# Reordering of the layer-3 attention schedule: sigmoid scores, evacuations, weighting passes, and transposes against matmuls

A Trainium2 kernel in raw Bass, reviewed for correctness before it was run.

## The reference

~~~python
import numpy as np
import jax
import jax.numpy as jnp
def _softmax(x, axis=-1):
    return jax.nn.softmax(x, axis=axis)
def _gelu(x):
    return jax.nn.gelu(x, approximate=True)
def _silu(x):
    return jax.nn.silu(x)
def _sigmoid(x):
    return jax.nn.sigmoid(x)
def _layernorm(x, axis=-1, eps=1e-5):
    m = jnp.mean(x, axis=axis, keepdims=True)
    v = jnp.var(x, axis=axis, keepdims=True)
    return (x - m) / jnp.sqrt(v + eps)
def _scatter_add(tgt, idx, src, axis=0):
    return tgt.at[idx].add(src)
def _segment_sum(src, seg, n):
    return jax.ops.segment_sum(src, seg, n)
kernel_name = 'mk_adj_resnorm_d4_adj_512_d500e2'
def setup_inputs(seed: int = 0):
    np.random.seed(seed)
    _w = jnp.asarray
    def _rec_inputs():
        import jax
        import jax.numpy as jnp
        _gk = jax.random.key(seed)
        x = -0.0005207 + 1.001 * jax.random.normal(jax.random.fold_in(_gk, 1), (2708, 512), jnp.float32)
        _w = (1.0 + jnp.arange(2708, dtype=jnp.float32)) ** -0.5
        _w = _w / _w.mean()
        _pij = jnp.clip(0.00590842 * _w[:, None] * _w[None, :], 0.0, 1.0)
        _a = jax.random.uniform(jax.random.fold_in(_gk, 2), (2708, 2708)) < _pij
        _a = jnp.logical_or(_a, jnp.swapaxes(_a, -1, -2))
        _a = jnp.logical_or(_a, jnp.eye(2708, dtype=bool))
        _af = _a.astype(jnp.float32)
        _af = _af * jax.random.uniform(jax.random.fold_in(_gk, 3), (2708, 2708), jnp.float32, 0.05, 5.41998)
        adj = _af
        return x, adj
    x, adj = _rec_inputs()
    def _L0_gnn_setup():
        import jax, jax.numpy as jnp
        import numpy as np
        N, DIN, F, H = (4096, 512, 64, 8)
        EPS = float(np.finfo(np.float64).eps)
        key = jax.random.key(seed)
        ks = jax.random.split(key, 6)
        scale_k = (6.0 / (DIN + F)) ** 0.5
        scale_a = (6.0 / (F + 1)) ** 0.5
        return {'x': jax.random.normal(ks[0], (N, DIN), jnp.float32), 'adj': jax.random.normal(ks[1], (N, N), jnp.float32), 'kernels': jax.random.uniform(ks[2], (H, DIN, F), jnp.float32, -scale_k, scale_k), 'attn_self': jax.random.uniform(ks[3], (H, F), jnp.float32, -scale_a, scale_a), 'attn_neigh': jax.random.uniform(ks[4], (H, F), jnp.float32, -scale_a, scale_a), 'biases': jnp.zeros((H, F), jnp.float32)}
    _L0_gnn_all = _L0_gnn_setup()
    _L0_gnn_in = {k: v for k, v in _L0_gnn_all.items() if k in ('kernels', 'attn_self', 'attn_neigh', 'biases', )}
    del _L0_gnn_all
    def _L1_gnn_setup():
        import jax, jax.numpy as jnp
        import numpy as np
        N = 8192
        D_IN = 512
        HEADS = 8
        DPH = 512 // HEADS
        EDGE_P = 0.01
        key = jax.random.key(seed)
        k1, k2, k3 = jax.random.split(key, 3)
        H = jax.random.normal(k1, (N, D_IN), dtype=jnp.float32)
        adj = (jax.random.uniform(k2, (N, N)) < EDGE_P).astype(jnp.float32)
        limit = float(np.sqrt(6.0 / (D_IN + DPH)))
        W = jax.random.uniform(k3, (HEADS, D_IN, DPH), jnp.float32, -limit, limit)
        b = jnp.zeros((HEADS, DPH), jnp.float32)
        return {'H': H, 'adj': adj, 'W': W, 'b': b}
    _L1_gnn_all = _L1_gnn_setup()
    _L1_gnn_in = {k: v for k, v in _L1_gnn_all.items() if k in ('W', 'b', )}
    del _L1_gnn_all
    def _L2_gnn_setup():
        import jax, jax.numpy as jnp
        import numpy as np
        IN_C, HID_C = (512, 512)
        ALPHA = 0.2
        N = 8192
        NEG_BIG = -9000000000000000.0
        key = jax.random.key(seed)
        k1, k2, k3, k4, k5, k6, k7 = jax.random.split(key, 7)
        h = jax.random.normal(k1, (N, IN_C), dtype=jnp.float32)
        adj = jax.random.randint(k2, (N, N), 0, 2).astype(jnp.float32)
        gain = np.sqrt(2.0 / (1.0 + ALPHA ** 2))
        lim_W = gain * np.sqrt(6.0 / (2 * IN_C + HID_C))
        W = jax.random.uniform(k3, (2 * IN_C, HID_C), jnp.float32, -lim_W, lim_W)
        lim_a = np.sqrt(1.0 / HID_C)
        a_w = jax.random.uniform(k4, (HID_C,), jnp.float32, -lim_a, lim_a)
        a_b = jax.random.uniform(k5, (), jnp.float32, -lim_a, lim_a)
        lim_fc = np.sqrt(1.0 / IN_C)
        fc_w = jax.random.uniform(k6, (IN_C, HID_C), jnp.float32, -lim_fc, lim_fc)
        fc_b = jax.random.uniform(k7, (HID_C,), jnp.float32, -lim_fc, lim_fc)
        return {'h': h, 'adj': adj, 'W': W, 'a_w': a_w, 'a_b': a_b, 'fc_w': fc_w, 'fc_b': fc_b}
    _L2_gnn_all = _L2_gnn_setup()
    _L2_gnn_in = {k: v for k, v in _L2_gnn_all.items() if k in ('W', 'a_w', 'a_b', 'fc_w', 'fc_b', )}
    del _L2_gnn_all
    def _L3_gnn_setup():
        import jax, jax.numpy as jnp
        import numpy as np
        N, F, H = (3072, 512, 4)
        D = F // H
        ALPHA = 0.5
        EPS = 1e-06
        def _batchnorm(x, gamma, beta):
            m = jnp.mean(x, axis=0)
            v = jnp.var(x, axis=0)
            return (x - m) * jax.lax.rsqrt(v + EPS) * gamma + beta
        def _masked_softmax(scores, mask):
            s = jnp.where(mask, scores, -jnp.inf)
            att = jax.nn.softmax(s, axis=-1)
            return jnp.where(mask, att, 0.0)
        def _mlp_block(x, Wm, bm, g, b):
            h = jax.nn.elu(x @ Wm.T + bm) + x
            return _batchnorm(h, g, b)
        key = jax.random.key(seed)
        ks = jax.random.split(key, 12)
        X = jax.random.normal(ks[0], (N, F), dtype=jnp.float32)
        eye = jnp.eye(N, dtype=jnp.float32)
        local = (jax.random.uniform(ks[1], (N, N)) < 32.0 / N).astype(jnp.float32)
        local = jnp.clip(local + eye, 0.0, 1.0)
        longr = (jax.random.uniform(ks[2], (N, N)) < 16.0 / N).astype(jnp.float32)
        longr = jnp.clip(longr + eye, 0.0, 1.0)
        W = jax.random.normal(ks[3], (H, D, D), dtype=jnp.float32) * 0.1
        V = jax.random.normal(ks[4], (H, 2, D, 1), dtype=jnp.float32) * 0.1
        return {'X': X, 'local_pattern': local, 'long_range_pattern': longr, 'W': W, 'V': V, 'enc_bn_gamma': jnp.ones((F,), jnp.float32), 'enc_bn_beta': jnp.zeros((F,), jnp.float32), 'enc_mlp_W': jax.random.normal(ks[5], (F, F), dtype=jnp.float32) * 0.02, 'enc_mlp_b': jnp.zeros((F,), jnp.float32), 'enc_mlp_bn_gamma': jnp.ones((F,), jnp.float32), 'enc_mlp_bn_beta': jnp.zeros((F,), jnp.float32), 'dec_mlp_W': jax.random.normal(ks[6], (F, F), dtype=jnp.float32) * 0.02, 'dec_mlp_b': jnp.zeros((F,), jnp.float32), 'dec_mlp_bn_gamma': jnp.ones((F,), jnp.float32), 'dec_mlp_bn_beta': jnp.zeros((F,), jnp.float32)}
    _L3_gnn_all = _L3_gnn_setup()
    _L3_gnn_in = {k: v for k, v in _L3_gnn_all.items() if k in ('W', 'V', 'enc_bn_gamma', 'enc_bn_beta', 'enc_mlp_W', 'enc_mlp_b', 'enc_mlp_bn_gamma', 'enc_mlp_bn_beta', 'dec_mlp_W', 'dec_mlp_b', 'dec_mlp_bn_gamma', 'dec_mlp_bn_beta', )}
    del _L3_gnn_all
    return {
        "x": x,
        "adj": adj,
        "L0_gnn_kernels": _L0_gnn_in["kernels"],
        "L0_gnn_attn_self": _L0_gnn_in["attn_self"],
        "L0_gnn_attn_neigh": _L0_gnn_in["attn_neigh"],
        "L0_gnn_biases": _L0_gnn_in["biases"],
        "L1_gnn_W": _L1_gnn_in["W"],
        "L1_gnn_b": _L1_gnn_in["b"],
        "L2_gnn_W": _L2_gnn_in["W"],
        "L2_gnn_a_w": _L2_gnn_in["a_w"],
        "L2_gnn_a_b": _L2_gnn_in["a_b"],
        "L2_gnn_fc_w": _L2_gnn_in["fc_w"],
        "L2_gnn_fc_b": _L2_gnn_in["fc_b"],
        "L3_gnn_W": _L3_gnn_in["W"],
        "L3_gnn_V": _L3_gnn_in["V"],
        "L3_gnn_enc_bn_gamma": _L3_gnn_in["enc_bn_gamma"],
        "L3_gnn_enc_bn_beta": _L3_gnn_in["enc_bn_beta"],
        "L3_gnn_enc_mlp_W": _L3_gnn_in["enc_mlp_W"],
        "L3_gnn_enc_mlp_b": _L3_gnn_in["enc_mlp_b"],
        "L3_gnn_enc_mlp_bn_gamma": _L3_gnn_in["enc_mlp_bn_gamma"],
        "L3_gnn_enc_mlp_bn_beta": _L3_gnn_in["enc_mlp_bn_beta"],
        "L3_gnn_dec_mlp_W": _L3_gnn_in["dec_mlp_W"],
        "L3_gnn_dec_mlp_b": _L3_gnn_in["dec_mlp_b"],
        "L3_gnn_dec_mlp_bn_gamma": _L3_gnn_in["dec_mlp_bn_gamma"],
        "L3_gnn_dec_mlp_bn_beta": _L3_gnn_in["dec_mlp_bn_beta"],
    }
def reference(x, adj, L0_gnn_kernels, L0_gnn_attn_self, L0_gnn_attn_neigh, L0_gnn_biases, L1_gnn_W, L1_gnn_b, L2_gnn_W, L2_gnn_a_w, L2_gnn_a_b, L2_gnn_fc_w, L2_gnn_fc_b, L3_gnn_W, L3_gnn_V, L3_gnn_enc_bn_gamma, L3_gnn_enc_bn_beta, L3_gnn_enc_mlp_W, L3_gnn_enc_mlp_b, L3_gnn_enc_mlp_bn_gamma, L3_gnn_enc_mlp_bn_beta, L3_gnn_dec_mlp_W, L3_gnn_dec_mlp_b, L3_gnn_dec_mlp_bn_gamma, L3_gnn_dec_mlp_bn_beta):
    import jax
    import jax.numpy as jnp
    def _L0_gnn_ref(x, adj, kernels, attn_self, attn_neigh, biases):
        import jax, jax.numpy as jnp
        import numpy as np
        N, DIN, F, H = (4096, 512, 64, 8)
        EPS = float(np.finfo(np.float64).eps)
        mask = (adj > 0).astype(x.dtype)
        outs = []
        for h in range(kernels.shape[0]):
            feats = x @ kernels[h]
            a_s = feats @ attn_self[h]
            a_n = feats @ attn_neigh[h]
            diff = a_s[:, None] - a_n[None, :]
            dense = jnp.exp(-(diff * diff)) * mask
            dense = dense / (dense.sum(axis=1, keepdims=True) + EPS)
            outs.append(dense @ feats + biases[h])
        out = jnp.concatenate(outs, axis=-1)
        return jax.nn.relu(out)
    def _L1_gnn_ref(H, adj, W, b):
        import jax, jax.numpy as jnp
        import numpy as np
        N = 8192
        D_IN = 512
        HEADS = 8
        DPH = 512 // HEADS
        EDGE_P = 0.01
        H_ = jnp.einsum('nd,hde->hne', H, W)
        out = jnp.einsum('nm,hme->hne', adj, H_) + b[:, None, :]
        return jnp.transpose(out, (1, 0, 2)).reshape(H.shape[0], HEADS * DPH)
    def _L2_gnn_ref(h, adj, W, a_w, a_b, fc_w, fc_b):
        import jax, jax.numpy as jnp
        import numpy as np
        IN_C, HID_C = (512, 512)
        ALPHA = 0.2
        N = 8192
        NEG_BIG = -9000000000000000.0
        Wh1 = h @ W[:IN_C]
        Wh2 = h @ W[IN_C:]
        s1 = Wh1 @ a_w
        s2 = Wh2 @ a_w
        e = s1[:, None] + s2[None, :] + a_b
        e = jnp.where(e >= 0, e, ALPHA * e)
        e = jnp.where(adj > 0, e, NEG_BIG)
        att = jax.nn.softmax(e, axis=1)
        return att @ (h @ fc_w + fc_b)
    def _L3_gnn_ref(X, local_pattern, long_range_pattern, W, V, enc_bn_gamma, enc_bn_beta, enc_mlp_W, enc_mlp_b, enc_mlp_bn_gamma, enc_mlp_bn_beta, dec_mlp_W, dec_mlp_b, dec_mlp_bn_gamma, dec_mlp_bn_beta):
        import jax, jax.numpy as jnp
        import numpy as np
        N, F, H = (3072, 512, 4)
        D = F // H
        ALPHA = 0.5
        EPS = 1e-06
        def _batchnorm(x, gamma, beta):
            m = jnp.mean(x, axis=0)
            v = jnp.var(x, axis=0)
            return (x - m) * jax.lax.rsqrt(v + EPS) * gamma + beta
        def _masked_softmax(scores, mask):
            s = jnp.where(mask, scores, -jnp.inf)
            att = jax.nn.softmax(s, axis=-1)
            return jnp.where(mask, att, 0.0)
        def _mlp_block(x, Wm, bm, g, b):
            h = jax.nn.elu(x @ Wm.T + bm) + x
            return _batchnorm(h, g, b)
        n = X.shape[0]
        Xh = X.reshape(n, H, D).transpose(1, 0, 2)
        Xw = jnp.einsum('hnd,hde->hne', Xh, W)
        f1 = jnp.einsum('hnd,hd->hn', Xw, V[:, 0, :, 0])
        f2 = jnp.einsum('hnd,hd->hn', Xw, V[:, 1, :, 0])
        sig = jax.nn.sigmoid(f1[:, :, None] + f2[:, None, :])
        lmask = (local_pattern != 0)[None]
        gmask = (long_range_pattern != 0)[None]
        local_att = _masked_softmax(local_pattern[None] * sig, lmask)
        long_att = _masked_softmax(long_range_pattern[None] * sig, gmask)
        att = ALPHA * long_att + (1.0 - ALPHA) * local_att
        Xa = jnp.einsum('hij,hjd->hid', att, Xw)
        Xc = Xa.transpose(1, 0, 2).reshape(n, F)
        Xn = _batchnorm(Xc, enc_bn_gamma, enc_bn_beta)
        emb = _mlp_block(Xn, enc_mlp_W, enc_mlp_b, enc_mlp_bn_gamma, enc_mlp_bn_beta)
        Yh = emb.reshape(n, H, D).transpose(1, 0, 2)
        Y = jnp.einsum('hij,hjd->hid', att, Yh)
        Y = jnp.einsum('hnd,hed->hne', Y, W)
        Yc = Y.transpose(1, 0, 2).reshape(n, F)
        Yc = jax.nn.elu(Yc)
        out = _mlp_block(Yc, dec_mlp_W, dec_mlp_b, dec_mlp_bn_gamma, dec_mlp_bn_beta)
        return out
    x = _layernorm(x + _L0_gnn_ref(x, adj, L0_gnn_kernels, L0_gnn_attn_self, L0_gnn_attn_neigh, L0_gnn_biases), axis=-1)
    x = _layernorm(x + _L1_gnn_ref(x, adj, L1_gnn_W, L1_gnn_b), axis=-1)
    x = _layernorm(x + _L2_gnn_ref(x, adj, L2_gnn_W, L2_gnn_a_w, L2_gnn_a_b, L2_gnn_fc_w, L2_gnn_fc_b), axis=-1)
    x = _layernorm(x + _L3_gnn_ref(x, adj, adj, L3_gnn_W, L3_gnn_V, L3_gnn_enc_bn_gamma, L3_gnn_enc_bn_beta, L3_gnn_enc_mlp_W, L3_gnn_enc_mlp_b, L3_gnn_enc_mlp_bn_gamma, L3_gnn_enc_mlp_bn_beta, L3_gnn_dec_mlp_W, L3_gnn_dec_mlp_b, L3_gnn_dec_mlp_bn_gamma, L3_gnn_dec_mlp_bn_beta), axis=-1)
    return x
_drawn_inputs = setup_inputs
def setup_inputs(seed=0):
    import zlib
    import numpy as np
    out = dict(_drawn_inputs(seed))
    spreads = {'L0_gnn_biases': (0.0, 0.1),
     'L1_gnn_b': (0.0, 0.8),
     'L3_gnn_enc_bn_gamma': (1.0, 0.2),
     'L3_gnn_enc_bn_beta': (0.0, 2.0),
     'L3_gnn_enc_mlp_b': (0.0, 0.8),
     'L3_gnn_enc_mlp_bn_gamma': (1.0, 0.2),
     'L3_gnn_enc_mlp_bn_beta': (0.0, 0.336),
     'L3_gnn_dec_mlp_b': (0.0, 0.646),
     'L3_gnn_dec_mlp_bn_gamma': (1.0, 0.2),
     'L3_gnn_dec_mlp_bn_beta': (0.0, 0.1)}
    factors = {'L2_gnn_fc_b': 2.922}
    for name, (base, spread) in spreads.items():
        noise = np.random.default_rng([zlib.crc32(name.encode()), seed]).standard_normal(out[name].shape)
        drawn = base * np.exp(spread * noise) if base else spread * noise
        out[name] = jnp.asarray(drawn.astype(out[name].dtype))
    for name, factor in factors.items():
        out[name] = (out[name] * factor).astype(out[name].dtype)
    return out
~~~

## The kernel before

This version passed the check below.

Parts that the change does not touch are left out, as marked.

~~~python
import concourse.bass as bass
from concourse import mybir
from contextlib import ExitStack
FP32 = mybir.dt.float32
F32R = mybir.dt.float32r
U8 = mybir.dt.uint8
ALU = mybir.AluOpType
ACT = mybir.ActivationFunctionType
AX = mybir.AxisListType
N = 2708
D = 512
T = 22
P = 128
NP = T * P
TAIL = N - (T - 1) * P
PAIRS = T // 2
KT = D // 128
H0, F0 = 8, 64
FW = F0 + 1
H3, D3 = 4, 128
CH = 2
CT = T // CH
CW = CT * P
TA = 6
GROUPS = [(a, min(a + 4, T)) for a in range(0, T, 4)]
NG = len(GROUPS)
EPS0 = 2.220446049250313e-16
LN_EPS = 1e-5
BN_EPS = 1e-6
HT = T // 2
FAR = 255.0
NEG = -9e15
LOW = -3e38
ACT_GROUP = 2
BN_RECORDS = [KT * PAIRS, KT * (PAIRS + 6), KT * (2 * PAIRS + 6)]
SQ_ON_ACT = [m % 5 in (0, 2, 4) for m in range(T)]
def wait(eng, sem, value):
    if isinstance(value, int) and value <= 0:
        return
    eng.wait_ge(sem, value)
def count(eng, value):
    return value if isinstance(value, int) else eng.to_reg(value)
def carry(eng, settled, value):
    eng.wait_ge(settled, value)
def pair_loop(eng, body, first=0, last=False):
    lo, hi = int(first), PAIRS - int(last)
    for i in range(lo):
        body(i)
    with eng.Fori(lo, hi) as i:
        body(i)
    if last:
        body(PAIRS - 1)
def build(nc, x, adj_rows, adj_cols, adj_tiles, ident, w0, a0_self, a0_neigh, b0, w1, b1, w2a, w2b, a2_w, a2_b,
          fc_w, fc_b, w3, w3t, v3a, v3b, enc_w, dec_w, b_mlp, g_bn, b_bn, out, dbg=None):
    top = ExitStack()
    kind = "ExternalOutput" if dbg else "Internal"
    def scratch(name, shape):
        return nc.dram_tensor(name, shape, FP32, kind=kind).ap()
    xs = [scratch(f"x_after_{k}", [T, P, D]) for k in range(3)]
    rows0 = scratch("score_rows_0", [H0, NP])
    rows2 = scratch("score_rows_2", [1, NP])
    rows3 = scratch("score_rows_3", [H3, NP])
    xw_dram = scratch("features_3", [T, P, D])
    rows_low = scratch("rows_low", [T, P, N])
    def sem(name):
        return top.enter_context(nc.semaphore(name))
    def sems(name, n=2):
        return [sem(f"{name}{k}") for k in range(n)]
    names = set()
    def sb(stack, name, shape, dt=FP32):
        k = 0
        while f"{name}_{k}" in names:
            k += 1
        names.add(f"{name}_{k}")
        return stack.enter_context(nc.sbuf_tensor(f"{name}_{k}", shape, dt))
    with top:
        idt = sb(top, "idt", [128, 128])
        f1 = sb(top, "f1", [128, T, H3])
        half = sb(top, "half", [128, 1])
        ab2 = sb(top, "ab2", [128, 1])
        bank = [top.enter_context(nc.psum_tensor(f"bank{k}", [128, 512], FP32)) for k in range(8)]
        acc = bank[0:2]
        turn = bank[2:5]
        etp, pj, sc = bank[5], bank[6], bank[7]
        set_const = sem("set_const")
        turned, turned_out = sem("turned"), sem("turned_out")
        proj_mm, proj_out = sem("proj_mm"), sem("proj_out")
        score_mm, score_out = sem("score_mm"), sem("score_out")
        x_in = sems("x_in")
        r_half, r_full = sem("r_half"), sem("r_full")
        ln_stats, ln_mean, ln_var, ln_rstd, ln_done = (sem(f"ln_{k}") for k in ("stats", "mean", "var", "rstd", "done"))
        xn_stored = sems("xn_stored")
        row_stored = sems("row_stored")
        def etp_view(n=P):
            return etp[:, 0:KT * n].rearrange("p (k n) -> p k n", k=KT)
        def turn_tile(pe, n, src):
            wait(pe, turned_out, n)
            for k in range(KT):
                t = pe.transpose(etp_view()[:, k, :], src[0:P, k * 128:(k + 1) * 128], idt[0:P, 0:P])
            t.then_inc(turned, 1)
        def keep_turned(act, n, xt):
            act.wait_ge(turned, n + 1)
            wait(act, proj_mm, n - 1)
            act.activation(xt[:, :, :], etp_view(), ACT.Copy).then_inc(turned_out, 1)
        def project(pe, n, xt, w, u_col, u_row, heads, blocked=False):
            pe.wait_ge(turned_out, n + 1)
            if heads:
                wait(pe, score_out, score_base[0] + n)
                for k in range(KT):
                    pe.matmul(sc[0:P, 0:heads], xt[:, k, :], u_col[:, k, :], start=(k == 0), stop=(k == KT - 1))
                for k in range(KT):
                    t = pe.matmul(sc[0:heads, 16:16 + P], u_row[:, k, :], xt[:, k, :],
                                  start=(k == 0), stop=(k == KT - 1))
                t.then_inc(score_mm, 1)
            wait(pe, proj_out, n)
            for k in range(KT):
                if blocked:
                    t = pe.matmul(pj[0:P, k * D3:(k + 1) * D3], xt[:, k, :], w[:, k, :], start=True, stop=True)
                else:
                    t = pe.matmul(pj[0:P, :], xt[:, k, :], w[:, k, :], start=(k == 0), stop=(k == KT - 1))
            t.then_inc(proj_mm, 1)
        score_base = [0]
        def ln_tile(dve, n, q, R, st, xn):
            dve.wait_ge(r_full, n + 1)
            dve.bn_stats(st[q][:, 0:6], R[q][:, :]).then_inc(ln_stats, 1)
            carry(dve, set_const, 1)
            dve.wait_ge(ln_stats, n + 1)
            dve.bn_aggr(st[q][:, 6:8], st[q][:, 0:6]).then_inc(ln_mean, 1)
            dve.wait_ge(ln_mean, n + 1)
            dve.tensor_scalar(st[q][:, 8:9], st[q][:, 7:8], LN_EPS, None, ALU.add).then_inc(ln_var, 1)
            dve.wait_ge(ln_rstd, n + 1)
        def ln_write(dve, n, q, R, st, dst):
            dve.tensor_scalar(dst, R[q][:, :], st[q][:, 6:7], st[q][:, 9:10], ALU.subtract, ALU.mult)\
               .then_inc(ln_done, 1)
        def ln_power(pool, n, q, st):
            pool.wait_ge(ln_var, n + 1)
            pool.tensor_tensor(st[q][:, 9:10], st[q][:, 8:9], half[0:P, :], ALU.pow).then_inc(ln_rstd, 1)
        L0 = ExitStack()
        u0s, u0n = sb(L0, "u0s", [128, KT, H0]), sb(L0, "u0n", [128, KT, H0])
        u2s, u2n = sb(L0, "u2s", [128, KT, 1]), sb(L0, "u2n", [128, KT, 1])
        u3s, u3n = sb(L0, "u3s", [128, KT, H3]), sb(L0, "u3n", [128, KT, H3])
        neg_t = sb(L0, "neg_t", [128, T, H0])
        s1 = sb(L0, "s1", [128, T])
        HB = sb(L0, "HB", [128, T, D])
        features_0 = ExitStack()
        HA = sb(features_0, "HA", [128, T, H0 * FW])
        with ExitStack() as ph:
            msk_stack = ExitStack()
            msk = sb(msk_stack, "msk", [P, T, NP], U8)
            w0_sb = sb(ph, "w0_sb", [128, KT, D])
# ... lines 151 to 278 left out
        with ExitStack() as ph:
# ... lines 280 to 292 left out
            EVAC_AT, TURN_AT, RESULT_AT = (3, 4, 5), 6, 12
            PARTS = [(a, min(a + 4, CT)) for a in range(0, CT, 4)]
# ... lines 295 to 303 left out
            with nc.Block() as block:
# ... lines 305 to 379 left out
                def _(act):
# ... lines 381 to 387 left out
                    for c in range(CH):
                        def body(hp):
                            for hh in (0, 1):
# ... lines 391 to 406 left out
                                for m in range(T):
# ... lines 408 to 410 left out
                                    if m in EVAC_AT and not first:
                                        evacuate(g - 1, 1 - hh, EVAC_AT.index(m))
                        head_loop(act, body, c, c == 0)
                    for k in range(len(PARTS)):
# ... lines 415 to 445 left out
        def norm_buffers(ph):
            R = [sb(ph, f"R{q}", [P, D]) for q in (0, 1)]
# ... lines 448 to 464 left out
        HR, HL = sb(L1, "HR", [P, T, D], F32R), sb(L1, "HL", [P, T, D], F32R)
# ... lines 466 to 681 left out
        with ExitStack() as ph:
# ... lines 683 to 695 left out
            with nc.Block() as block:
# ... lines 697 to 742 left out
                def _(dve):
# ... lines 744 to 752 left out
                    def masked_max(j, q):
# ... lines 754 to 760 left out
                        dve.tensor_scalar(stat[q][:, 1:2], stat[q][:, 0:1], -1.0, None, ALU.mult)\
                           .then_inc(nmax_ready, 1)
                    def keep(j, g):
                        u = NG * j + g
                        a, b = GROUPS[g]
# ... lines 766 to 796 left out
                    for g in range(NG):
                        keep(0, g)
                    def body(i):
                        for q in (0, 1):
# ... lines 801 to 803 left out
                            for g in range(NG):
                                if not (isinstance(i, int) and j + 1 >= T):
                                    parity["q"] = 1 - q
                                    keep(j + 1, g)
                                if g == 0 and not head:
                                    result(j - 1, 1 - q)
# ... lines 810 to 821 left out
                def _(pe):
                    pe.wait_ge(c_in, 32)
                    def turn_group(j, q, g):
                        u = NG * j + g
                        a, b = GROUPS[g]
# ... lines 827 to 858 left out
                    for g in range(NG):
                        turn_group(0, 0, g)
                    def body(i):
                        for q in (0, 1):
                            j = 2 * i + q
                            head = isinstance(i, int) and j == 0
                            for g in range(NG):
                                if not (isinstance(i, int) and j + 1 >= T):
                                    turn_group(j + 1, 1 - q, g)
                                mul_group(j, q, g)
                                if g == 2 and not head:
# ... lines 870 to 920 left out
        HEADS = H3 * PAIRS
        UNITS = 2 * HEADS
        LAST = N - (PAIRS - 1) * P2
# ... lines 924 to 926 left out
        with ExitStack() as ph:
            HA = sb(ph, "HA", [P, T, D])
# ... lines 929 to 937 left out
            rec = sb(ph, "rec", [128, KT, PAIRS, 6])
            ha_in, pad_zero = sem("ha_in"), sem("pad_zero")
            fb_in, rows_in = [sem(f"att_in{h}") for h in range(H3)], sems("att_rows_in")
            sig_ready, mx_ready, nm_ready, p_ready = (sem(f"att_{k}") for k in ("sig", "mx", "nm", "p"))
            t_grp, kept_dve, kept_act, m_done = sem("att_t_grp"), sem("att_kept_dve"), sem("att_kept_act"), sem("att_m_done")
            weights_stored = sems("weights_stored")
            rc_ready, ri_ready, ri_turned, ri_row, ri_stored, ri_in = (
                sem(f"ri_{k}") for k in ("rc", "ready", "turned", "row", "stored", "in"))
            xr_ready, xn_ready, xct_stored = sem("xr_ready"), sem("xn_ready"), sems("xct_stored")
            acc_t = bank[0:2]
            ring = bank[2:7]
            small = bank[7]
            def place(u):
                return 2 * (u // 8) + u % 2, (u % 8) // 2, u % 2
            def slot(u):
                return v[u % 4 if u % 4 < 3 else 3 + (u // 4) % 2]
            def before(u):
                return u - 4 if u % 4 < 3 else u - 8
            def kept(g_index):
                u, g = divmod(g_index, NG)
                if g == ACT_GROUP:
                    return kept_act, u + 1
                return kept_dve, u * (NG - 1) + g + 1 - int(g > ACT_GROUP)
            def keep_tile(u, g):
                a, b = GROUPS[g]
                return (pt[(u // 2) % 2][:, a:b, u % 2, :],
                        ring[(NG * u + g) % len(ring)][:, 0:(b - a) * P].rearrange("p (t n) -> p t n", n=P))
            def keep_free(eng, u):
                n = u // 2
                if n >= 2:
                    eng.wait_ge(m_done, n - 1)
                    eng.wait_ge(weights_stored[n % 2], 16 * NG * (n // 2))
            with nc.Block() as block:
                @block.sync
                def _(sp):
                    sp.dma_start(fB[:, 0, :], rows3[0, 0:N].partition_broadcast(P)).then_inc(fb_in[0], 16)
                    for h in range(1, H3):
                        sp.dma_start(fB[:, h, :], rows3[h, 0:N].partition_broadcast(P)).then_inc(fb_in[h], 16)
                    sp.dma_start(HA[:, :, :], xw_dram.rearrange("t p d -> p t d")).then_inc(ha_in, 16)
                    sp.dma_start(gb[:, 0, :, :], g_bn).then_inc(gb_in, 16)
                    sp.dma_start(gb[:, 1, :, :], b_bn).then_inc(gb_in, 16)
                    sp.dma_start(mlp_b[:, :, :], b_mlp).then_inc(gb_in, 16)
                    for n in range(HEADS):
                        p = n // H3
                        if n % H3 == 1 and p >= 1:
                            sp.wait_ge(ri_row, p)
                            sp.dma_start(ri_dram[p - 1], rrow[:, :]).then_inc(ri_stored, 16)
                            sp.wait_ge(ri_stored, 16 * p)
                            wait(sp, xn_ready, p - 1)
                            sp.dma_start(riB[:, :, :].rearrange("p h n -> p (h n)"),
                                         ri_dram[p - 1].rearrange("u n -> (u n)").partition_broadcast(P))\
                              .then_inc(ri_in, 16)
                        for g, (a, b) in enumerate(GROUPS):
                            sp.wait_ge(*kept(NG * (2 * n + 1) + g))
                            sp.dma_start(weights[n][:, a:b, :], pt[n % 2][:, a:b, :, :].rearrange("p t r n -> p t (r n)"))\
                              .then_inc(weights_stored[n % 2], 16)
                        if n % H3 == 2 and p >= 1:
                            sp.wait_ge(xn_ready, p)
                            sp.dma_start(xct_dram[p - 1], xr[(p - 1) % 2][:, :, :]).then_inc(xct_stored[(p - 1) % 2], 16)
                    p = PAIRS
                    sp.wait_ge(ri_row, p)
                    sp.dma_start(ri_dram[p - 1], rrow[:, :]).then_inc(ri_stored, 16)
                    sp.wait_ge(ri_stored, 16 * p)
                    sp.wait_ge(xn_ready, p - 1)
                    sp.dma_start(riB[:, :, :].rearrange("p h n -> p (h n)"),
                                 ri_dram[p - 1].rearrange("u n -> (u n)").partition_broadcast(P)).then_inc(ri_in, 16)
                    sp.wait_ge(xn_ready, p)
                    sp.dma_start(xct_dram[p - 1], xr[(p - 1) % 2][:, :, :]).then_inc(xct_stored[(p - 1) % 2], 16)
                    sp.wait_ge(xct_stored[0], 16 * ((PAIRS + 1) // 2))
                    sp.wait_ge(xct_stored[1], 16 * (PAIRS // 2))
                    for k in (0, 1):
                        sp.wait_ge(weights_stored[k], 16 * NG * (HEADS // 2))
                @block.gpsimd
                def _(pool):
                    def scaled(p):
                        pool.wait_ge(xr_ready, H3 * (p + 1))
                        pool.wait_ge(ri_in, 16 * (p + 1))
                        pool.tensor_tensor(xr[p % 2][:, :, :], xr[p % 2][:, :, :], riB[:, :, :], ALU.mult)\
                            .then_inc(xn_ready, 1)
                    for r in (0, 1):
                        pool.dma_start(rows[r][:, :], rows_low[r]).then_inc(rows_in[r], 16)
                    for u in range(UNITS):
                        p = u // 8
                        pool.wait_ge(mx_ready, u + 1)
                        pool.tensor_scalar(nm[:, u % 16:u % 16 + 1], mx[:, u % 16:u % 16 + 1], -1.0, None, ALU.mult).then_inc(nm_ready, 1)
                        if u % 8 >= 6 and p + 1 < PAIRS:
                            r = u % 2
                            pool.dma_start(rows[r][:, :], rows_low[2 * (p + 1) + r]).then_inc(rows_in[r], 16)
                        if u % 8 == 6 and p >= 1:
                            scaled(p - 1)
                    scaled(PAIRS - 1)
                    bn_power(pool, 0)
                @block.scalar
                def _(act):
                    def score(u):
                        t, h, r = place(u)
                        if before(u) >= 0:
                            act.wait_ge(t_grp, NG * (before(u) + 1))
                        if u < 8 and r == 0:
                            act.wait_ge(fb_in[h], 16)
                        act.activation(slot(u)[:, 0:N], fB[:, h, :], ACT.Sigmoid, bias=f1[:, t, h:h + 1])\
                           .then_inc(sig_ready, 1)
                    def expo(u):
                        act.wait_ge(nm_ready, u + 1)
                        act.activation(slot(u)[:, 0:N], slot(u)[:, 0:N], ACT.Exp, bias=nm[:, u % 16:u % 16 + 1],
                                       accum_out=rs[:, u % 16:u % 16 + 1]).then_inc(p_ready, 1)
                    def keep(u):
                        dst, src = keep_tile(u, ACT_GROUP)
                        keep_free(act, u)
                        act.wait_ge(t_grp, NG * u + ACT_GROUP + 1)
                        act.activation(dst, src, ACT.Copy).then_inc(kept_act, 1)
                    def ri_out(p):
                        act.wait_ge(ri_turned, p + 1)
                        wait(act, ri_stored, 16 * p)
                        act.activation(rrow[:, :], small[0:2 * H3, 0:P], ACT.Copy).then_inc(ri_row, 1)
                    for u in range(4):
                        score(u)
                    for b in range(0, UNITS, 4):
                        more = b + 4 < UNITS
                        expo(b)
                        if b > 0:
                            keep(b - 1)
                        expo(b + 1)
                        expo(b + 2)
                        keep(b)
                        expo(b + 3)
                        if more:
                            score(b + 4)
                        keep(b + 1)
                        if more:
                            score(b + 5)
                        if b % 8 == 0 and b > 0:
                            ri_out(b // 8 - 1)
                        if more:
                            score(b + 6)
                        keep(b + 2)
                        if more:
                            score(b + 7)
                    keep(UNITS - 1)
                    ri_out(PAIRS - 1)
                @block.vector
                def _(dve):
                    def weigh(u):
                        t, h, r = place(u)
                        if h == 0:
                            dve.wait_ge(rows_in[r], 16 * (u // 8 + 1))
                        dve.wait_ge(sig_ready, u + 1)
                        s = slot(u)
                        dve.tensor_tensor_reduce(s[:, 0:N], s[:, 0:N], rows[r][:, :], 1.0, LOW, ALU.mult, ALU.max,
                                                 mx[:, u % 16:u % 16 + 1]).then_inc(mx_ready, 1)
                    def keep(u, g):
                        dst, src = keep_tile(u, g)
                        if g == 0:
                            keep_free(dve, u)
                        dve.wait_ge(t_grp, NG * u + g + 1)
                        dve.tensor_copy(dst, src).then_inc(kept_dve, 1)
                    def raw(n):
                        p, h = divmod(n, H3)
                        dve.wait_ge(m_done, n + 1)
                        if h == 0 and p >= 2:
                            dve.wait_ge(xct_stored[p % 2], 16 * (p // 2))
                            dve.wait_ge(bn_rec, KT * (p - 1))
                        dve.tensor_copy(xr[p % 2][:, h, :], acc_t[n % 2][:, 0:P2]).then_inc(xr_ready, 1)
                    def records(p):
                        dve.wait_ge(xn_ready, p + 1)
                        for c in range(KT):
                            dve.bn_stats(rec[:, c, p, :], xr[p % 2][:, c, 0:(LAST if p == PAIRS - 1 else P2)])\
                               .then_inc(bn_rec, 1)
                    def inverse(p):
                        lo, hi = 8 * (p % 2), 8 * (p % 2) + 8
                        dve.wait_ge(p_ready, 8 * p + 8)
                        if p >= 1:
                            dve.wait_ge(ri_turned, p)
                        dve.reciprocal(rc[:, :], rs[:, lo:hi]).then_inc(rc_ready, 1)
                        dve.wait_ge(rc_ready, p + 1)
                        dve.scalar_tensor_tensor(out=ri[:, :], in0=nm[:, lo:hi], scalar=1e20, in1=rc[:, :],
                                                 op0=ALU.is_lt, op1=ALU.mult).then_inc(ri_ready, 1)
                    for s in v:
                        dve.memset(s[:, N:NP], 0.0).then_inc(pad_zero, 1)
                    for u in range(3):
                        weigh(u)
                    for u in range(UNITS):
                        for g in range(NG):
                            if g != ACT_GROUP:
                                keep(u, g)
                            if g == 0 and u % 2 == 0 and u >= 4:
                                raw(u // 2 - 2)
                            if g == 4 and u + 3 < UNITS:
                                weigh(u + 3)
                            if g == 3 and u % 8 == 0 and u > 0:
                                inverse(u // 8 - 1)
                        if u % 8 == 5 and u > 8:
                            records(u // 8 - 1)
                    inverse(PAIRS - 1)
                    raw(HEADS - 2)
                    raw(HEADS - 1)
                    dve.wait_ge(gb_in, 48)
                    dve.tensor_scalar(mlp_nb[:, :, :].rearrange("p a k -> p (a k)"),
                                      mlp_b[:, :, :].rearrange("p a k -> p (a k)"), -1.0, None, ALU.mult).then_inc(nb_ready, 1)
                    records(PAIRS - 1)
                    bn_finish(dve, 0, rec)
                @block.tensor
                def _(pe):
                    def turn_group(u, g):
                        a, b = GROUPS[g]
                        index = NG * u + g
                        if g == 0:
                            pe.wait_ge(p_ready, u + 1)
                        if index >= len(ring):
                            pe.wait_ge(*kept(index - len(ring)))
                        for m in range(a, b):
                            t = pe.transpose(ring[index % len(ring)][:, (m - a) * P:(m - a + 1) * P],
                                             slot(u)[:, m * P:(m + 1) * P], idt[:, :])
                        t.then_inc(t_grp, 1)
                    def mul(n, lo, hi):
                        h = n % H3
                        for m in range(lo, hi):
                            if m == 0 and n >= 2:
                                pe.wait_ge(xr_ready, n - 1)
                            if m % 4 == 0 or m == lo:
                                for r in (0, 1):
                                    pe.wait_ge(*kept(NG * (2 * n + r) + m // 4))
                            t = pe.matmul(acc_t[n % 2][:, 0:P2], HA[:, m, h * D3:(h + 1) * D3],
                                          pt[n % 2][:, m, :, :].rearrange("p r n -> p (r n)"),
                                          start=(m == 0), stop=(m == T - 1))
                        if hi == T:
                            t.then_inc(m_done, 1)
                    def turn_ri(p):
                        pe.wait_ge(ri_ready, p + 1)
                        wait(pe, ri_row, p)
                        pe.transpose(small[0:2 * H3, 0:P], ri[:, :], idt[:, :]).then_inc(ri_turned, 1)
                    pe.wait_ge(pad_zero, len(v))
                    for u in range(UNITS):
                        for g in range(NG):
                            if u == 2 and g == 0:
                                pe.wait_ge(ha_in, 16)
                            if u >= 2:
                                base = 11 * (u % 2)
                                mul(u // 2 - 1, base + 11 * g // NG, base + 11 * (g + 1) // NG)
                            turn_group(u, g)
                        if u % 8 == 0 and u > 0:
                            turn_ri(u // 8 - 1)
                    mul(HEADS - 1, 0, T)
                    turn_ri(PAIRS - 1)
        tail = ExitStack()
        EM = sb(tail, "EM", [P, T, D])
        PART_PAIRS = (2, 2, 3, 4)
        def part_of(p):
            return 0 if p < 2 else 1 if p < 4 else 2 if p < 7 else 3
        CHUNKS = [(a, min(a + 512, NP)) for a in range(0, NP, 512)]
        NCH = len(CHUNKS)
        with ExitStack() as ph:
            XT = sb(ph, "XT", [P, KT, NP])
            HM = sb(ph, "HM", [P, KT, NP])
            w_sb = sb(ph, "w_sb", [128, KT, D])
            wt_sb = sb(ph, "wt_sb", [128, H3, D3])
            e = [sb(ph, f"e{k}", [P, 512]) for k in range(4)]
            s = [sb(ph, f"s{k}", [P, 512]) for k in range(2)]
            rec = sb(ph, "rec", [128, KT, NCH, 6])
            c_in, m_in = sem("mlp1_in"), [sem(f"mlp1_x_in{k}") for k in range(4)]
            x_ready, z_done, e_ready, s_ready, h_ready = (sem(f"mlp1_{k}") for k in ("x", "z", "e", "s", "h"))
            y_dve, y_act, em_mm, em_dve, em_act = (sem(f"mlp1_{k}") for k in ("y_dve", "y_act", "em_mm", "em_dve", "em_act"))
            with nc.Block() as block:
                @block.sync
                def _(sp):
                    for p in range(PAIRS):
                        sp.dma_start(XT[:, :, p * P2:(p + 1) * P2], xct_dram[p]).then_inc(m_in[part_of(p)], 16)
                        if p == 0:
                            sp.dma_start(w_sb[:, :, :], enc_w).then_inc(c_in, 16)
                    sp.dma_start(wt_sb[:, :, :], w3t.rearrange("p (h d) -> p h d", h=H3)).then_inc(c_in, 16)
                @block.scalar
                def _(act):
                    for c, (a, b) in enumerate(CHUNKS):
                        for f in range(KT):
                            n = KT * c + f
                            act.wait_ge(z_done, n + 1)
                            if n >= len(e):
                                act.wait_ge(s_ready, n - len(e) + 1)
                            act.activation(e[n % 4][:, 0:b - a], bank[n % 8][:, 0:b - a], ACT.Exp,
                                           bias=mlp_b[:, 0, f:f + 1]).then_inc(e_ready, 1)
                    act.wait_ge(bn_step, 8)
                    for c, (a, b) in enumerate(CHUNKS):
                        for k in (0, 1):
                            act.activation(HM[:, k, a:b], HM[:, k, a:b], ACT.Identity, bias=bn_f[:, 1, k:k + 1],
                                           scale=bn_f[:, 0, k:k + 1]).then_inc(y_act, 1)
                        for t in range(4 * c, min(4 * c + 4, T)):
                            if t % 2:
                                act.wait_ge(em_mm, t + 1)
                                act.activation(EM[:, t, :], bank[t % 8][:, :], ACT.Copy).then_inc(em_act, 1)
                @block.vector
                def _(dve):
                    def norm(c):
                        a, b = CHUNKS[c]
                        for p in range(a // P2, b // P2):
                            dve.wait_ge(m_in[part_of(p)], 16 * PART_PAIRS[part_of(p)])
                        for k in range(KT):
                            dve.tensor_scalar(XT[:, k, a:b], XT[:, k, a:b], bn_f[:, 0, k:k + 1], bn_f[:, 1, k:k + 1],
                                              ALU.mult, ALU.add).then_inc(x_ready, 1)
                    dve.wait_ge(nb_ready, 1)
                    norm(0)
                    norm(1)
                    for c, (a, b) in enumerate(CHUNKS):
                        w = b - a
                        valid = min(b, N) - a
                        for f in range(KT):
                            n = KT * c + f
                            if f == 1 and c + 2 < NCH:
                                norm(c + 2)
                            dve.wait_ge(e_ready, n + 1)
                            dve.wait_ge(x_ready, KT * (c + 1))
                            wait(dve, h_ready, n - 1)
                            dve.scalar_tensor_tensor(out=s[n % 2][:, 0:w], in0=e[n % 4][:, 0:w], scalar=1.0,
                                                     in1=XT[:, f, a:b], op0=ALU.min, op1=ALU.add).then_inc(s_ready, 1)
                            dve.wait_ge(s_ready, n + 1)
                            dve.scalar_tensor_tensor(out=HM[:, f, a:b], in0=bank[n % 8][:, 0:w],
                                                     scalar=mlp_nb[:, 0, f:f + 1], in1=s[n % 2][:, 0:w],
                                                     op0=ALU.max, op1=ALU.add).then_inc(h_ready, 1)
                            dve.wait_ge(h_ready, n + 1)
                            dve.bn_stats(rec[:, f, c, :], HM[:, f, a:a + valid]).then_inc(bn_rec, 1)
                    bn_finish(dve, 1, rec)
                    for c, (a, b) in enumerate(CHUNKS):
                        for k in (2, 3):
                            dve.tensor_scalar(HM[:, k, a:b], HM[:, k, a:b], bn_f[:, 0, k:k + 1], bn_f[:, 1, k:k + 1],
                                              ALU.mult, ALU.add).then_inc(y_dve, 1)
                        for t in range(4 * c, min(4 * c + 4, T)):
                            if t % 2 == 0:
                                dve.wait_ge(em_mm, t + 1)
                                dve.tensor_copy(EM[:, t, :], bank[t % 8][:, :]).then_inc(em_dve, 1)
                @block.gpsimd
                def _(pool):
                    bn_power(pool, 1)
                @block.tensor
                def _(pe):
                    pe.wait_ge(c_in, 32)
                    for c, (a, b) in enumerate(CHUNKS):
                        pe.wait_ge(x_ready, KT * (c + 1))
                        for f in range(KT):
                            n = KT * c + f
                            if n >= 8:
                                pe.wait_ge(h_ready, n - 7)
                            for k in range(KT):
                                t = pe.matmul(bank[n % 8][:, 0:b - a], w_sb[:, k, f * 128:(f + 1) * 128], XT[:, k, a:b],
                                              start=(k == 0), stop=(k == KT - 1))
                            t.then_inc(z_done, 1)
                    pe.wait_ge(h_ready, KT * NCH)
                    for t in range(T):
                        if t % 4 == 0:
                            pe.wait_ge(y_act, 2 * (t // 4) + 2)
                            pe.wait_ge(y_dve, 2 * (t // 4) + 2)
                        if t >= 8:
                            pe.wait_ge(em_act if t % 2 else em_dve, (t - 8) // 2 + 1)
                        for h in range(H3):
                            mm = pe.matmul(bank[t % 8][:, h * D3:(h + 1) * D3], HM[:, h, t * P:(t + 1) * P], wt_sb[:, h, :],
                                           start=True, stop=True)
                        mm.then_inc(em_mm, 1)
        H2 = sb(tail, "H2", [P, KT, NP])
        with ExitStack() as ph:
            RING = 4
# ... lines 1296 to 1299 left out
            Y = [sb(ph, f"Y{k}", [P, H3, P2]) for k in (0, 1)]
# ... lines 1301 to 1422 left out
        with ExitStack() as ph:
            NB = 4
            xin = [sb(ph, f"xin{k}", [P, D]) for k in range(NB)]
            R = [sb(ph, f"R{k}", [P, D]) for k in range(NB)]
# ... lines 1427 to 1430 left out
            BASE = 3 * T
# ... lines 1432 to 1537 left out
def kernel(**inputs):
# ... lines 1539 to 1544 left out
    aps = {k: nc.dram_tensor(f"in_{k}", a.shape, _mybir.dt.from_np(a.dtype), kind="ExternalInput").ap()
           for k, a in arrays.items()}
    out = nc.dram_tensor("out_0", (T, P, D), _mybir.dt.float32, kind="ExternalOutput").ap()
# ... lines 1548 to 1551 left out
~~~

## The change

The change tightens the software pipeline of the attention phase of the last layer. ScalarE computes the four scores of a batch in the order 0, 3, 1, 2, because the fourth score has its own alternating buffer and need not wait for the transposes of the batch just before. VectorE then issues the weighting passes at per-unit positions, and its wait on `sig_ready` is remapped to the new order. TensorE issues a group's transposes before the slice of accumulating matmuls, and each batch's ScalarE evacuations now all end within their own trip.

~~~diff
--- before.py
+++ after.py
@@ -31,8 +31,10 @@
 FAR = 255.0
 NEG = -9e15
 LOW = -3e38
 ACT_GROUP = 2
+SCORE_ORDER = (0, 3, 1, 2)
+WEIGH_AT = (1, 4, 3, 3)
 BN_RECORDS = [KT * PAIRS, KT * (PAIRS + 6), KT * (2 * PAIRS + 6)]
 SQ_ON_ACT = [m % 5 in (0, 2, 4) for m in range(T)]
 def wait(eng, sem, value):
     if isinstance(value, int) and value <= 0:
@@ -1049,40 +1051,37 @@
                     def ri_out(p):
                         act.wait_ge(ri_turned, p + 1)
                         wait(act, ri_stored, 16 * p)
                         act.activation(rrow[:, :], small[0:2 * H3, 0:P], ACT.Copy).then_inc(ri_row, 1)
-                    for u in range(4):
-                        score(u)
+                    for k in SCORE_ORDER:
+                        score(k)
                     for b in range(0, UNITS, 4):
                         more = b + 4 < UNITS
                         expo(b)
-                        if b > 0:
-                            keep(b - 1)
                         expo(b + 1)
                         expo(b + 2)
                         keep(b)
                         expo(b + 3)
                         if more:
-                            score(b + 4)
+                            score(b + SCORE_ORDER[0] + 4)
+                            score(b + SCORE_ORDER[1] + 4)
                         keep(b + 1)
                         if more:
-                            score(b + 5)
+                            score(b + SCORE_ORDER[2] + 4)
                         if b % 8 == 0 and b > 0:
                             ri_out(b // 8 - 1)
-                        if more:
-                            score(b + 6)
                         keep(b + 2)
                         if more:
-                            score(b + 7)
-                    keep(UNITS - 1)
+                            score(b + SCORE_ORDER[3] + 4)
+                        keep(b + 3)
                     ri_out(PAIRS - 1)
                 @block.vector
                 def _(dve):
                     def weigh(u):
                         t, h, r = place(u)
                         if h == 0:
                             dve.wait_ge(rows_in[r], 16 * (u // 8 + 1))
-                        dve.wait_ge(sig_ready, u + 1)
+                        dve.wait_ge(sig_ready, u // 4 * 4 + SCORE_ORDER.index(u % 4) + 1)
                         s = slot(u)
                         dve.tensor_tensor_reduce(s[:, 0:N], s[:, 0:N], rows[r][:, :], 1.0, LOW, ALU.mult, ALU.max,
                                                  mx[:, u % 16:u % 16 + 1]).then_inc(mx_ready, 1)
                     def keep(u, g):
@@ -1121,9 +1120,9 @@
                             if g != ACT_GROUP:
                                 keep(u, g)
                             if g == 0 and u % 2 == 0 and u >= 4:
                                 raw(u // 2 - 2)
-                            if g == 4 and u + 3 < UNITS:
+                            if g == WEIGH_AT[u % 4] and u + 3 < UNITS:
                                 weigh(u + 3)
                             if g == 3 and u % 8 == 0 and u > 0:
                                 inverse(u // 8 - 1)
                         if u % 8 == 5 and u > 8:
@@ -1168,14 +1167,14 @@
                         pe.transpose(small[0:2 * H3, 0:P], ri[:, :], idt[:, :]).then_inc(ri_turned, 1)
                     pe.wait_ge(pad_zero, len(v))
                     for u in range(UNITS):
                         for g in range(NG):
+                            turn_group(u, g)
                             if u == 2 and g == 0:
                                 pe.wait_ge(ha_in, 16)
                             if u >= 2:
                                 base = 11 * (u % 2)
                                 mul(u // 2 - 1, base + 11 * g // NG, base + 11 * (g + 1) // NG)
-                            turn_group(u, g)
                         if u % 8 == 0 and u > 0:
                             turn_ri(u // 8 - 1)
                     mul(HEADS - 1, 0, T)
                     turn_ri(PAIRS - 1)
~~~

## The check

The check is the build for the chip, then a run in the instruction-level simulator with its race detector on. The run must end, and the outputs must be finite and agree with the reference within bounds. The ways it can end:

A. it passes
B. a data race: two accesses to the same memory (SBUF, PSUM or DRAM) that nothing orders, a PSUM bank conflict among them
C. a semaphore race: a wait that different increments can meet, or an increment or clear that is not ordered with a wait and can change what the wait sees
D. deadlock or hang: instructions wait on each other for ever, whether the build finds the cycle, the simulator stops, or the run times out
E. NaN or inf turns up in an output or on the way
F. wrong values: finite, but they differ from the reference by more than the check allows
G. a read of memory that was never written or still holds another tile's data, or an access out of bounds
H. the build refuses the kernel: no space, an operand or instruction that the hardware rules do not allow, or a check of the builder such as low-precision accumulation
I. the chip stops the program with an error

## The review, before the run

**`fB` loads against `score` (least trusted).** SyncE loads four slices with separate DMAs and semaphores: `sp.dma_start(fB[:, h, :], ...).then_inc(fb_in[h], 16)`. The only consumer wait is in `score`: `if u < 8 and r == 0: act.wait_ge(fb_in[h], 16)`. That guard lets the even unit of a head wait on behalf of the odd one, so unit 2h must be scored before unit 2h+1. This held for the old order 0, 1, 2, 3.

The new order is 0, 3, 1, 2.
- `score(0)` has h=0, r=0 and waits for `fb_in[0]`.
- `score(3)` comes next. `place(3)` gives t=1, h=1, r=1, so it takes no `fb_in` wait, and `before(3)` is -5, so it takes no `t_grp` wait either.
- It reads `fB[:, 1, :]`, yet the wait on `fb_in[1]` comes only with `score(2)`, two activations later.

The same happens in the next batch, scored 4, 7, 5, 6. `score(7)` reads `fB[:, 3, :]`, and `fb_in[3]` is first awaited by `score(6)`.

Nothing else orders these. `fb_in[0]` reaching 16 says nothing of the second DMA; the Trainium skill's "DMA: Bandwidth & Descriptors" says completion is not FIFO per issuing engine. The timing is close too. Each slice is 128 × 2708 × 4 bytes, about 1.39 MB or roughly 4 µs, while `score(0)` takes about 2.5 µs. `score(3)` can therefore start while its slice is still being written.

**`sig_ready` counts.** The increments come in order 0, 3, 1, 2. The wait `u // 4 * 4 + SCORE_ORDER.index(u % 4) + 1` gives 1, 3, 4, 2, then 5, 7, 8, 6. These match, and ScalarE is the only incrementer.

**Score slots.** `score(u)` waits `t_grp >= NG * (before(u) + 1)`. `v[0..2]` come back after 4 units, and `v[3]`/`v[4]` alternate after 8. `score(7)` uses fresh `v[4]`; `score(11)` waits for unit 3's transposes. Safe.

**Deadlock, batch b=0.**
- `expo(3)` needs `weigh(3)`, now after `keep(0,1)`; `weigh(3)` needs only sig 2.
- `weigh(4)` at u=1, g=4 needs sig 5, and `score(4)` precedes `keep(1)`.
- `weigh(5)` at u=2, g=3 needs sig 7, and `score(5)` precedes `keep(2)`.
- `weigh(6)` at u=3, g=3 needs sig 8, and `score(6)` precedes `keep(3)`.
- `weigh(7)` at u=4, g=1 needs sig 6, already met.

Later batches repeat this. `ri_out(0)` at b=8 follows `score(13)`, which needs unit 9 turned, and `turn_ri(0)` sits after unit 8. No cycle.

**PE order and PSUM ring.** `turn_group` waits `kept(index - len(ring))` over five banks. `mul` waits for units already evacuated or whose evacuation needs no later PE work. For (u,1) the ScalarE keep of unit u-1 is needed; `keep(b + 3)` is now issued earlier, and `keep(b + 1)` now also follows `score(b + 7)`, which waits at most for the transposes of unit b-1. Safe.

**`acc_t`, `pt`, `xr`.** `raw(n)` at unit 2n+4 follows `m_done` n+1, raised at unit 2n+3. `mul(n+2)` starts at unit 2n+6 after `xr_ready`. `keep_free` still checks `m_done` and `weights_stored`. Safe.

**`rows`, `mx`, `nm`, `rs`.** `weigh` stays in unit order. `weigh(8)` at u=5 needs the reload pool issues after `mx_ready` 7, from `weigh(6)` at u=3. `inverse(0)` at u=8 precedes `weigh(16)` at u=13, so reuse modulo 16 holds.

**Tail counts.** `keep(b + 3)` covers units 3 to 87, so `kept_act` ends at 88. `sig_ready` also ends at 88.

**Shapes, dtypes and numerics.** Unchanged.

The unordered DMA write and ScalarE read of `fB[:, 1, :]` is a definite finding for the race detector, early in the phase. Missing data or NaN is a less likely first report of the same hole.

A 3%, B 87%, C 1%, D 2%, E 2%, F 1%, G 3%, H 0.5%, I 0.5%

Forecast: B

## The result

The version failed with a data race.

~~~text
RaceCondition: Single-core race (core 0)
READ(fB_0) without proper synchronization with prior op WRITE(fB_0) that updates att_in1 to 16, but this READ only waited on att_in1 >= 0. The prior op is SDMA packets on HWDGE queue of SP (qSPDynamicHW) engines 0,1,2,3,4,5,6,7,8,9,10,11,12,13,14,15 (#182 on engine 0).
Prior Instruction I-6409 :  SP DMACopy out=[dt.float32@fB_0_set+2708:[[10832, 128], [1, 2708]]] in=[dt.float32@score_rows_3_set+2816:[[0, 128], [1, 2708]]] queue=qSPDynamicHW mode=Copy oob_is_err=True cce_op=AluOpType.bypass single_packet=False ant_dge_precooked=True  update:S[att_in1]+=16
Current Instruction I-7263 : ACT Activation out=[dt.float32@v3_0_set:[[2816, 128], [1, 2708]]] in=[dt.float32@fB_0_set+2708:[[10832, 128], [1, 2708]], dt.float32@f1_0_set+5:[[88, 128], [1, 1]], 1, 0] func=ActivationFunctionType.Sigmoid  update:S[att_sig]++1
~~~

## The repair

A later version passed the same check. Against the failing version:

~~~diff
--- before.py
+++ after.py
@@ -1029,19 +1029,19 @@
                             scaled(p - 1)
                     scaled(PAIRS - 1)
                     bn_power(pool, 0)
                 @block.scalar
                 def _(act):
                     def score(u):
                         t, h, r = place(u)
                         if before(u) >= 0:
                             act.wait_ge(t_grp, NG * (before(u) + 1))
-                        if u < 8 and r == 0:
+                        if u < 8:
                             act.wait_ge(fb_in[h], 16)
                         act.activation(slot(u)[:, 0:N], fB[:, h, :], ACT.Sigmoid, bias=f1[:, t, h:h + 1])\
                            .then_inc(sig_ready, 1)
                     def expo(u):
                         act.wait_ge(nm_ready, u + 1)
                         act.activation(slot(u)[:, 0:N], slot(u)[:, 0:N], ACT.Exp, bias=nm[:, u % 16:u % 16 + 1],
                                        accum_out=rs[:, u % 16:u % 16 + 1]).then_inc(p_ready, 1)
                     def keep(u):
                         dst, src = keep_tile(u, ACT_GROUP)
~~~

## Why

**The fault.** The four slices of `fB` are loaded by four separate DMAs. Slice 0 signals `fb_in[0]`; slices 1 to 3 come from `sp.dma_start(fB[:, h, :], rows3[h, 0:N].partition_broadcast(P)).then_inc(fb_in[h], 16)`. In the code shown, the only waits on these semaphores are in `score`, under `if u < 8 and r == 0: act.wait_ge(fb_in[h], 16)`.

Units 2h and 2h+1 both read slice h, but only the even one (r = 0) waits. The odd unit relies on ScalarE scoring its even partner first. The old loop `for u in range(4): score(u)` did that. The change replaced it with `for k in SCORE_ORDER: score(k)`, where `SCORE_ORDER = (0, 3, 1, 2)`.

**Order of events on ScalarE.**
1. `score(0)`: h = 0, r = 0. It waits for `fb_in[0]` and reads slice 0.
2. `score(3)`: `place(3)` gives t = 1, h = 1, r = 1. `before(3)` is 3 - 8 = -5, so there is no `t_grp` wait. r = 1, so there is no `fb_in` wait. It reads `fB[:, 1, :]`.
3. `score(1)`: reads slice 0 again.
4. `score(2)`: the first instruction to wait for `fb_in[1]`.

**Reading the message.** The input `fB_0_set+2708` is one slice of 2708 elements in, so h = 1. The bias `f1_0_set+5` is t·4 + h with four heads, so t = 1 and h = 1, which is unit 3. The output is `v3_0_set`, in agreement with `slot(3)`, which is `v[3]`. The earlier write is the SP copy that "updates att_in1 to 16", and the reader "only waited on att_in1 >= 0", which means no wait at all. Having waited for `fb_in[0]` proves nothing about the second DMA.

The next batch has the same hole. Its order is 4, 7, 5, 6, so `score(7)` reads slice 3 before `score(6)` waits for `fb_in[3]`. The message shows one report, so this second one is read from the code only.

**The repair.** One line changes: `if u < 8 and r == 0:` becomes `if u < 8:`. Every one of the first eight scores now waits for the slice that it reads, whatever the order. `score(3)` waits for `fb_in[1]` and `score(7)` for `fb_in[3]`.

This is a cure. Each semaphore belongs to one DMA and is awaited at its full count of 16, so the read is ordered after the data has landed. The added waits cannot block for ever: SyncE issues all four loads as its first instructions in this block, with no wait of the block's code in front of them. `u < 8` is still enough, because every head has been awaited on ScalarE before `score(8)`.

**What has nothing to do with it.** The remapped `sig_ready` wait, `WEIGH_AT`, the moved `keep` calls and the exchange of `turn_group` and `mul` on TensorE are all unchanged in the version that passed. `SCORE_ORDER` is unchanged as well: the order is legal once each score carries its own wait.

**Not settled.** Whether the simulator would have reported `score(7)` separately is not shown, nor what values the racing read would have returned.

## On a chip

Harm is possible on a chip: `score(3)` may read bytes of `fB[:, 1, :]` that have not landed, which would give wrong scores for row tile 1, head 1. This rests on the code and on the Trainium skill's "DMA: Bandwidth & Descriptors", which says that completion is not FIFO per issuing engine and that only the full count of 16 means that all data has landed. Whether the timing exposes it on hardware is not run.

## The review in hindsight

The review named the cause, the instruction pair and the letter. The deciding step was to treat the guard `if u < 8 and r == 0` as a promise about order ("That guard lets the even unit of a head wait on behalf of the odd one, so unit 2h must be scored before unit 2h+1") and then walk the new order 0, 3, 1, 2 against it with `place` and `before` worked out.

It also found the second instance in `score(7)`, which the one-line repair covers and the message does not show. Its clearances of the `sig_ready` remap, the PE order and the slot reuse are borne out by the later version, which kept all of those lines and passed.

The timing estimate (about 4 µs for a slice against 2.5 µs for a score) was not needed for the forecast: the message rests on a missing wait. It bears only on how likely the harm is on a chip.

## What to carry to other kernels

When a change reorders instructions on one engine, list every wait that is issued under a condition such as "first use" or "even unit only", and check that the instruction holding the wait still comes before each one that relied on it. Remapping the counts for downstream readers, as was done here for `sig_ready`, does not cover the upstream waits. A wait for one of several loads issued in sequence by one engine does not cover a later one, since the completion of one tells nothing of the next; a wait on the later load's own semaphore, or at the full total of a shared one, does. A wait placed on each reader survives a reordering of the readers where the awaited count does not depend on their order, as with one semaphore per load; a count such as the one on `sig_ready` must still be remapped.
